# A change to a kernel

A Trainium2 kernel in raw Bass. Each change is traced through the code before it is run; then its result is given, and at the end why.

## The inputs

The reference program's inputs, by name, type and shape:

~~~text
L0_attn_x: float32 [16, 256, 128]
L0_attn_w_attn: float32 [128, 384]
L0_attn_b_attn: float32 [384]
L0_attn_w_proj: float32 [128, 128]
L0_attn_b_proj: float32 [128]
L0_ffn_router_w: float32 [128, 8]
L0_ffn_router_b: float32 [8]
L0_ffn_w1: float32 [8, 128, 1024]
L0_ffn_b1: float32 [8, 1024]
L0_ffn_w2: float32 [8, 512, 128]
L0_ffn_b2: float32 [8, 128]
L1_attn_Wq: float32 [128, 128]
L1_attn_Wk: float32 [128, 128]
L1_attn_Wv: float32 [128, 128]
L1_attn_Wo: float32 [128, 128]
L1_attn_gn_weight: float32 [128]
L1_attn_gn_bias: float32 [128]
L1_ffn_wqkv: float32 [2, 128, 1536]
L1_ffn_q_scale: float32 [2, 64]
L1_ffn_k_scale: float32 [2, 64]
L1_ffn_wo: float32 [2, 512, 128]
L1_ffn_ln_g: float32 [2, 128]
L1_ffn_ln_b: float32 [2, 128]
L1_ffn_w1: float32 [2, 128, 682]
L1_ffn_b1: float32 [2, 682]
L1_ffn_w2: float32 [2, 341, 128]
L1_ffn_b2: float32 [2, 128]
~~~

## The kernel

This version passes the check below. Parts that the changes do not touch are left out, as marked.

~~~python
import numpy as np
from contextlib import ExitStack
from dataclasses import dataclass
from typing import Callable
import concourse.bass as bass
from concourse import mybir
F32 = mybir.dt.float32
BF16 = mybir.dt.bfloat16
ACT = mybir.ActivationFunctionType
ALU = mybir.AluOpType
AX = mybir.AxisListType
P = 128
B, T = 16, 256
# ... lines 14 to 19 left out
EPS = 1e-5
# ... lines 21 to 35 left out
class Stage:
    sync: Callable
    tensor: Callable
    scalar: Callable
    vector: Callable
    gpsimd: Callable
    there: Callable
    free: Callable
def nothing(eng):
    pass
def in_one_block(nc, stages):
    with nc.Block() as block:
        @block.sync
        def _(sp):
            for st in stages:
                st.sync(sp)
        @block.tensor
        def _(pe):
            for st in stages:
                st.tensor(pe)
        @block.scalar
        def _(act):
            for st in stages:
                st.scalar(act)
        @block.vector
        def _(dve):
            for st in stages:
                st.vector(dve)
        @block.gpsimd
        def _(pool):
            for st in stages:
                st.gpsimd(pool)
def runs(u, total):
    return not isinstance(u, int) or 0 <= u < total
def is_first(u):
    return isinstance(u, int) and u == 0
def at_least(u, n):
    return not isinstance(u, int) or u >= n
def local_attention(nc, g, sem, room, layer, prev, turn=0, load_table=True, tail=None, head=None):
    U = B * CH
    S0, B0, H0 = turn * U, turn * B, turn * 16 * B
    wq, wo, tab = g.l1_wqkv[layer], g.l1_wo[layer], g.l1_tab[layer]
    qk_ps, qkT_ps, pt_ps, z_ps = g.bank[0], g.bank[1], g.bank[5], g.bank[7][:, 0:T]
    v_ps, ol = g.bank[2][:, 0:T], (g.bank[2][:, T:2 * T], g.bank[6][:, 0:T])
    s_ps, s_pair, ls = (g.bank[3], g.bank[4]), g.bank_pair3[:, :, 0:T], g.bank_pair3[:, :, T:T + 2]
    sq, t1, t2, t3, ss, lnn, rn, qk, v, hT = (room[x] for x in ("sq", "t1", "t2", "t3", "ss", "lnn", "rn", "qk", "v", "hT"))
    nm, rl, pr, pt, o0, oT = (room[x] for x in ("nm", "rl", "pr", "pt", "o0", "oT"))
    h_zero, proj_ready, sq_ready = sem("h_zero"), sem("proj_ready"), sem("sq_ready")
    h_there = [sem(f"h_there{k}") for k in range(2)]
    rotated, summed, ss_ready, ln_ready, rn_ready = sem("rotated"), sem("summed"), sem("ss_ready"), sem("ln_ready"), sem("rn_ready")
    scaled, turned, qk_ready, s_ready, nm_ready = sem("scaled"), sem("turned"), sem("qk_ready"), sem("s_ready"), sem("nm_ready")
    p_ready, rl_ready, normed, ptp_ready, pt_ready = sem("p_ready"), sem("rl_ready"), sem("normed"), sem("ptp_ready"), sem("pt_ready")
    vp_ready, v_ready, ol_ready, o0_ready, o_ready = sem("vp_ready"), sem("v_ready"), sem("ol_ready"), sem("o0_ready"), sem("o_ready")
    wo_ready, z_ready, masked = sem("wo_ready"), sem("z_ready"), sem("masked")
    mm = nc.tensor.matmul
    def tokens(x, b):
        return x[:, ds(b * T, T)] if not isinstance(b, int) else x[:, b * T:(b + 1) * T]
    def steps(i):
        for k in range(2):
            for j in range(CH):
                yield CH * (2 * i + k) + j, 2 * i + k, k, j
    def begins(s, only):
        return runs(s, U) and (s == only if only is not None else not (is_first(s) and head is not None))
    def others(engine, eng, s):
        if tail is not None and isinstance(s, int):
            for step, k in tail.get((engine, s), ()):
                if engine == "gpsimd":
                    eng.wait_ge(normed, S0 + min(s - 2, U))
                    eng.wait_ge(scaled, S0 + min(s, U))
                    eng.wait_ge(summed, S0 + min(s + 1, U))
                step(eng, k)
    def sync(sp):
        for b in range(B):
            z, h = tokens(g.z, b), hT[:, b % 2, :]
            if b % 2 == 0:
                prev.there(sp, b // 2)
            if b >= 2:
                sp.wait_ge(vp_ready, S0 + CH * (b - 1))
            sp.dma_start(h[0:64, :], z[0:64, :]).then_inc(h_there[b % 2], 16)
            sp.dma_start(h[64:P, 1:T], z[64:P, 0:T - 1]).then_inc(h_there[b % 2], 16)
# ... lines 116 to 122 stand in the diff
                if is_first(s):
                    if layer == 0:
                        pe.wait_ge(h_zero, turn // 2 + 1)
                    prev.free(pe, 0)
                    pe.wait_ge(g.late_loaded, 16)
                if at_least(s, 1):
                    pe.wait_ge(rotated, S0 + s)
                for t in range(2):
                    ins = mm(qk_ps[:, t * T:(t + 1) * T].rearrange("p (n c) -> p n c", n=2), hT[:, k, t * P:(t + 1) * P], wq[:, 0:2, j, :],
                             start=(t == 0), stop=(t == 1), skip_group_check=True)
                ins.then_inc(proj_ready, 1)
            if only is not None:
                continue
            u = s - 2
            if runs(u, U):
# ... lines 138 to 143 stand in the diff
                            r = slice(h * LD, (h + 1) * LD)
                            ins = mm(s_ps[h][w * WIN:(w + 1) * WIN, col:col + n], qk[r, j % 2, q0:q0 + WIN], qk[r, j % 2, T + k0:T + k0 + n],
                                     start=False, stop=True, skip_group_check=True)
                ins.then_inc(s_ready, 1)
            u = s - 4
            if runs(u, U):
                pe.wait_ge(g.late_loaded, 16)
                pe.wait_ge(pt_ready, S0 + u + 1)
                pe.wait_ge(v_ready, S0 + (s if not isinstance(s, int) else min(s, U)))
                if at_least(u, 1):
                    pe.wait_ge(o_ready, S0 + u)
                if is_first(u):
                    prev.free(pe, 6)
                for spans in (((0, P, 0), (0, P + WIN, 0)), ((P, P, 1), (P + WIN, WIN, 1))):
                    for r, (q0, n, tile) in enumerate(spans):
                        rows = slice(r * WIN, (r + 1) * WIN)
                        for h in range(2):
                            ins = mm(ol[r][h * LD:(h + 1) * LD, q0:q0 + n], v[rows, j, tile, h * LD:(h + 1) * LD], pt[rows, j % 2, h, q0:q0 + n],
                                     start=(q0 == 0), stop=True, skip_group_check=True)
                ins.then_inc(ol_ready, 1)
            u = s - 5
            if runs(u, U):
                c = (j - 5) % CH
                pe.wait_ge(o_ready, S0 + u + 1)
                if is_first(u):
                    prev.free(pe, 7)
# ... lines 170 to 186 stand in the diff
                if at_least(s, 1):
                    pe.wait_ge(v_ready, S0 + s)
                if at_least(s, 4):
                    pe.wait_ge(o0_ready, S0 + s - 3)
                for t in range(2):
                    ins = mm(v_ps[:, t * P:(t + 1) * P], hT[:, k, t * P:(t + 1) * P], wq[:, 2, j, :], start=(t == 0), stop=(t == 1), skip_group_check=True)
                ins.then_inc(vp_ready, 1)
            u = s - 1
            if runs(u, U):
                pe.wait_ge(scaled, S0 + u + 1)
                if is_first(u):
                    prev.free(pe, 1)
                if at_least(u, 1):
                    pe.wait_ge(qk_ready, S0 + u)
                for n in range(2):
# ... lines 202 to 207 stand in the diff
    def gpsimd(pool):
        def body(i):
            for s, b, k, j in steps(i):
                u = s - 3
                if runs(u, U):
                    pool.wait_ge(rl_ready, S0 + u + 1)
                    x = pr[:, (j - 3) % 2, :, :].rearrange("p h (t n) -> p (h t) n", t=2)
                    pool.tensor_tensor(x, x, rl[:, (j - 3) % 2, :, :].rearrange("p h t -> p (h t)").unsqueeze(2).to_broadcast([P, 4, P]), ALU.mult).then_inc(normed, 1)
                u = s - 1
                if runs(u, U):
                    pool.wait_ge(rn_ready, S0 + u + 1)
                    pool.wait_ge(summed, S0 + u + 1)
                    x = t3[:, (j - 1) % 2, :].rearrange("p (m d) -> p m d", m=8)
                    pool.tensor_tensor(x, x, rn[:, (j - 1) % 2, :].unsqueeze(2).to_broadcast([P, 8, LD]), ALU.mult).then_inc(scaled, 1)
                if runs(s, U):
                    pool.wait_ge(rotated, S0 + s + 1)
                    if at_least(s, 2):
                        pool.wait_ge(turned, S0 + s - 1)
                    pool.tensor_tensor(t3[:, j % 2, :], t1[:, j % 2, :], t2[:, j % 2, :], ALU.add).then_inc(summed, 1)
                others("gpsimd", pool, s)
        if layer == 0:
            pool.memset(hT[64:P, :, 0:1], 0.0).then_inc(h_zero, 1)
            pool.wait_ge(h_zero, turn // 2 + 1)
        rounds(pool, 1, B // 2 - 1, 2, body)
        pool.wait_ge(normed, S0 + U)
    def scalar_body(act, i, only=None):
        for s, b, k, j in steps(i):
            u = s - 2
            if only is None and runs(u, U):
                act.wait_ge(turned, S0 + u + 1)
# ... lines 238 to 249 stand in the diff
                    act.wait_ge(ss_ready, S0 + s - 1)
# ... lines 251 to 264 stand in the diff
                if at_least(u, 2):
                    act.wait_ge(o_ready, S0 + u - 1)
                act.activation(o0[:, j % 2, :], ol[0], ACT.Copy).then_inc(o0_ready, 1)
            u = s - 2
            if runs(u, U):
                act.wait_ge(nm_ready, S0 + u + 1)
                if at_least(u, 2):
                    act.wait_ge(ptp_ready, S0 + u - 1)
                for h in range(2):
                    for t in range(2):
                        ins = act.activation(pr[:, j % 2, h, t * P:(t + 1) * P], s_ps[h][:, t * P:(t + 1) * P], ACT.Exp,
                                             bias=nm[:, j % 2, h, t:t + 1], accum_out=ls[:, h, t:t + 1])
                ins.then_inc(p_ready, 1)
            if runs(s, U):
                act.wait_ge(vp_ready, S0 + s + 1)
                if at_least(s, 4):
                    act.wait_ge(ol_ready, S0 + s - 3)
                act.activation(v[:, j, :, :].rearrange("p a b -> p (a b)"), v_ps, ACT.Copy).then_inc(v_ready, 1)
            others("scalar", act, s)
    def scalar(act):
        if load_table:
            act.preload_act_table_set(LN_EXP)
        rounds(act, 1, B // 2, 1, lambda i: scalar_body(act, i))
# ... lines 288 to 311 stand in the diff
                dve.tensor_tensor(z, z_ps, z, ALU.add).then_inc(z_ready, 1)
            u = s - 2
            if only is None and runs(u, U):
                dve.wait_ge(s_ready, S0 + u + 1)
                dve.tensor_reduce(nm[:, j % 2, :, :], s_pair.rearrange("p h (t n) -> p h t n", t=2), AX.X, ALU.max, negate=True).then_inc(nm_ready, 1)
            if begins(s, only):
                if is_first(s):
                    dve.wait_ge(g.tabled, 8)
                dve.wait_ge(sq_ready, S0 + s + 1)
                if at_least(s, 2):
                    dve.wait_ge(summed, S0 + s - 1)
                dve.tensor_tensor(t1[:, j % 2, :], qk_ps, tab[:, 0, :], ALU.mult)
                halves = lambda x: x.rearrange("p (m a e) -> p m a e", m=8, a=2)
# ... lines 325 to 336 stand in the diff
    if head is not None:
        head["tensor"] = lambda pe: tensor_body(pe, 0, only=0)
        head["scalar"] = lambda act: scalar_body(act, 0, only=0)
        head["vector"] = lambda dve: vector_body(dve, 0, only=0)
    def there(eng, s):
        eng.wait_ge(z_ready, B0 + 2 * s + 2)
    def free(eng, bank):
        last = (rotated, qk_ready, o_ready, rl_ready, rl_ready, pt_ready, o_ready, z_ready)
        eng.wait_ge(last[bank], B0 + B if bank == 7 else S0 + U)
    return Stage(sync=sync, tensor=tensor, scalar=scalar, vector=vector, gpsimd=gpsimd, there=there, free=free)
IN_TAIL = {("gpsimd", 64): (0,), ("gpsimd", 65): (1,), ("gpsimd", 66): (2,), ("gpsimd", 67): (3,),
           ("tensor", 64): (0,), ("tensor", 66): (1,), ("tensor", 67): (2,), ("tensor", 68): (3,),
           ("scalar", 65): (0,), ("scalar", 67): (1,), ("scalar", 68): (2,), ("scalar", 69): (3,),
           ("vector", 69): (0,), ("vector", 70): (1,)}
def constants():
    f = {}
    eye = np.eye(P, dtype=np.float32)
    f["center"] = eye - np.float32(1 / P)
    f["mean"] = np.full((P, P), 1 / P, np.float32)
    ch = np.arange(P)
    f["tiny"] = np.tile(np.array([2.0 ** 20 * 1e-24, 10 * np.log(2.0), EPS, 0], np.float32), (P, 1))
    f["ones"] = np.ones((P, P), np.float32)
    pos = np.arange(T, dtype=np.float32)
    half = np.arange(0, LD, 2, dtype=np.float32)
    inv = (1.0 / np.float32(10000.0) ** (half / np.float32(LD))).astype(np.float32)
    ang = (pos[:, None] * inv[None]).astype(np.float32).astype(np.float64)
    base = ((half + 0.4 * LD) / (1.4 * LD)).astype(np.float64)
    power = (pos - T // 2) / float(WIN // 2)
    sc = base[None] ** power[:, None].astype(np.float64)
    e = np.arange(LD) % (LD // 2)
    sign = np.where(np.arange(LD) < LD // 2, -1.0, 1.0)[None]
    c, s, x = np.cos(ang)[:, e], np.sin(ang)[:, e] * sign, sc[:, e]
    by_tile = lambda m: m.reshape(2, P, LD).transpose(1, 0, 2)
    f["l1_base"] = np.stack([np.stack([by_tile(m * x * 8.0), by_tile(m / x)], 2) for m in (c, s)], 1)
    d8 = ch % SD
    inv8 = (1.0 / np.float32(10000.0) ** (np.arange(0, SD, 2, dtype=np.float32) / np.float32(SD))).astype(np.float32)
    ang8 = (pos[:, None] * inv8[None]).astype(np.float32).astype(np.float64)
    c, s = np.cos(ang8)[:, d8 // 2].T, np.sin(ang8)[:, d8 // 2].T * np.where(d8 % 2 == 0, -1.0, 1.0)[:, None]
    r8 = SD ** -0.5
    f["l0_tab"] = np.stack([np.concatenate([c * r8, c], 1), np.concatenate([s * r8, s], 1)], 1)
    c, s = np.cos(ang8)[:, d8 % 4].T, np.sin(ang8)[:, d8 % 4].T * np.where(d8 < 4, -1.0, 1.0)[:, None]
    gam = 1.0 - 2.0 ** (-5.0 - (ch // SD)[:, None])
    up, down = gam ** pos[None].astype(np.float64) * r8, gam ** -pos[None].astype(np.float64)
    f["r1_tab"] = np.stack([np.concatenate([c * up, c * down], 1), np.concatenate([s * up, s * down], 1)], 1)
    f["head_center"] = eye - (ch[:, None] // SD == ch[None] // SD) / SD
    f["head_mean"] = (ch[:, None] // SD == ch[None] // SD) / SD
    b = {}
    b["before"] = (ch[:, None] < ch[None]).astype(np.float32)
    b["ones16"] = np.ones((P, P), np.float32)
    b["ident"] = eye
    f["ident32"] = eye
    seen = np.triu(np.ones((P, P)))
    f["tri_01"] = np.concatenate([seen, seen], 1)
    f["own8"] = (ch[:, None] % 32 // SD == np.arange(4)[None]).astype(np.float32)
    b["tri_q"] = np.concatenate([1 - seen.T, np.zeros((P, P)), 1 - seen.T], 1) * -FAR
    f["spare"] = N + 1 + np.arange(BLOCKS)[None] * P + np.arange(P)[:, None]
    f["row_of"] = np.arange(P)[:, None] * TILES
    f["tile_of"] = np.tile(1 + np.arange(TILES), (P, 1))
    f["row_in_block"] = np.tile(np.arange(P), (P, 1))
    f["below8"] = np.tile((np.arange(EX)[None] < np.arange(EX)[:, None]).reshape(1, -1), (P, 1))
    f["down8"] = np.tile(8.0 - np.arange(8), (P, 1))
    f["block_of"] = np.tile(np.arange(BLOCKS), (P, 1))
    q, n = np.arange(P)[:, None], np.arange(P)[None]
    own_first = np.where((q < WIN) & (n >= WIN), P + q - n, q - n)
    b["band_q"] = np.where((np.concatenate([q - n, own_first], 1) >= 0) & (np.concatenate([q - n, own_first], 1) <= WIN), 0, MASKED)
    f = {k: np.ascontiguousarray(v.reshape(P, -1), np.float32) for k, v in f.items()}
    b = {k: v.reshape(P, -1) for k, v in b.items()}
    return f, b
def layer_norm(nc, g, sem, room, src, dst, center, mean, shift=False, gain=None, bias=None, load=None, prev=None, load_table=True, turn=0, shifted=0, gained=0, feed=None, banks=((0, 1, 2, 3), (4, 5)), within=None, then=None):
    W = 2 * T
    U = N // W
    NB, VB = len(banks[0]), len(banks[1])
    LAG = 2
    FED = 4
    S0, SH0, G0 = turn * U, shifted * U, gained * U
    sq, lnv, rstd = (room[x] for x in ("norm_sq", "norm_lnv", "norm_rstd"))
    h_zero, h_low, h_ready, c_ready, sq_ready = sem("h_zero"), sem("h_low"), sem("h_ready"), sem("c_ready"), sem("sq_ready")
    var_ready, ln_ready, r_ready, normed_ready, done = sem("var_ready"), sem("ln_ready"), sem("r_ready"), sem("normed_ready"), sem("done")
    cb, vb = ([g.bank[k] for k in ks] for ks in banks)
    begun = dict(tensor=0, scalar=0, vector=0, gpsimd=0)
# ... lines 417 to 440 left out
    def tensor_step(pe, s):
# ... lines 442 to 457 left out
        if u >= 0:
            pe.wait_ge(sq_ready, S0 + u + 1)
            if u < VB and prev is not None:
                prev.free(pe, banks[1][u])
            if u >= VB:
                pe.wait_ge(ln_ready, S0 + u - VB + 1)
            nc.tensor.matmul(vb[u % VB], mean, sq[:, u % NB, :], start=True, stop=True).then_inc(var_ready, 1)
# ... lines 465 to 471 left out
    def scalar_step(act, s):
        u = s - LAG
        if u >= 0:
# ... lines 475 to 477 left out
            act.activation(lnv[:, u % 2, :], vb[u % VB], ACT.Ln, bias=g.tiny[:, 2:3]).then_inc(ln_ready, 1)
        if s < U:
# ... lines 480 to 482 left out
            act.activation(sq[:, s % NB, :], cb[s % NB], ACT.Square).then_inc(sq_ready, 1)
        if u >= 0:
            act.wait_ge(ln_ready, S0 + u + 1)
            if u >= NB:
                act.wait_ge(normed_ready, S0 + u - NB + 1)
            act.activation(rstd[:, u % NB, :], lnv[:, u % 2, :], ACT.Exp, scale=-0.5).then_inc(r_ready, 1)
# ... lines 489 to 495 left out
    def vector_step(dve, u):
# ... lines 497 to 500 left out
        if gain is not None:
            dve.wait_ge(normed_ready, S0 + u + 1)
            dve.tensor_scalar(part(dst, u), part(dst, u), gain, bias, ALU.mult, ALU.add).then_inc(done, 1)
# ... lines 504 to 513 left out
        for (engine, at), ks in within["when"].items():
# ... lines 515 to 518 left out
    def free(eng, bank):
        if bank in banks[0]:
            eng.wait_ge(normed_ready, S0 + U - NB + banks[0].index(bank) + 1)
        elif bank in banks[1]:
            eng.wait_ge(ln_ready, S0 + U - VB + banks[1].index(bank) + 1)
        elif feed is not None:
            feed.free(eng, bank)
        elif prev is not None:
            prev.free(eng, bank)
    return Stage(sync=sync, tensor=tensor, scalar=scalar, vector=vector, gpsimd=gpsimd, there=there, free=free)
def gated_ffn(nc, g, sem, room, layer, last, prev, turn=0, then=None):
    W = 2 * T
    U = N // W
    NC = len(HCH)
    S0 = turn * U
# ... lines 534 to 543 left out
    def tensor(pe):
        def body(i):
            for j in range(2):
                s = 2 * i + j
                if runs(s, U):
                    prev.there(pe, s)
                    for c, (c0, n) in enumerate(HCH):
                        if is_first(s):
# ... lines 552 to 573 left out
    def scalar(act):
        def body(i):
            for j in range(2):
                s = 2 * i + j
                if runs(s, U):
                    for c, (c0, n) in enumerate(HCH):
                        act.wait_ge(up_ready, NC * S0 + NC * s + c + 1)
                        act.activation(gl[0:n, c, :], bank(s, c, 1)[0:n], ACT.Gelu, bias=b1[0:n, NC + c:NC + c + 1]).then_inc(gl_ready, 1)
# ... lines 582 to 585 left out
    def vector(dve):
        def body(i):
            for j in range(2):
                s = 2 * i + j
                if runs(s, U):
                    for c, (c0, n) in enumerate(HCH):
# ... lines 592 to 594 left out
                        dve.scalar_tensor_tensor(y[0:n, j, c, :], bank(s, c, 0)[0:n], b1[0:n, c:c + 1], gl[0:n, c, :], ALU.add, ALU.mult).then_inc(y_ready, 1)
# ... lines 596 to 598 left out
                if runs(u, U):
                    dve.wait_ge(down_ready, S0 + u + 1)
                    dve.scalar_tensor_tensor(part(g.z, u), g.bank[down_bank[1 - j]], b2, part(g.z, u), ALU.add, ALU.add).then_inc(z_ready, 1)
                    if last:
                        dve.wait_ge(z_ready, S0 + u + 1)
                        dve.scalar_tensor_tensor(part(g.x, u), part(g.z, u), 0.5, part(g.x, u), ALU.mult, ALU.add).then_inc(x_ready, 1)
# ... lines 605 to 607 left out
    def free(eng, bank):
        if bank in down_bank:
            eng.wait_ge(z_ready, S0 + U - 1 + down_bank.index(bank))
        else:
            eng.wait_ge(y_ready, NC * S0 + NC * U)
# ... lines 613 to 621 left out
def store(nc, g, x_out, stored, prev):
    W = 2 * T
# ... lines 624 to 629 left out
def layers(nc, g, begin, late, l0_tab, r1_tab, x_out, stored):
    W = 2 * T
    with ExitStack() as ctx:
# ... lines 633 to 645 left out
        att = dict(sq=[2, 2 * T], t1=[2, 2 * T], t2=[2, 2 * T], t3=[2, 2 * T], ss=[2, 8], lnn=[2, 8], rn=[2, 8], qk=[2, 2 * T], v=[CH, 2, P],
                   nm=[2, 2, 2], rl=[2, 2, 2], pr=[2, 2, T], pt=[2, 2, T], o0=[2, T], oT=[2, T], hT=[2, T], y=[2, len(HCH), W])
        ret = dict(hT=[T], turn=[2 * T], qk=[2, 2 * T], kz=[2, 4, T], vm=[2, 2, 4 * (P + SD)], vn=[P], kt=[P], st=[2, P], t1=[2 * T], t2=[2 * T])
        norm = dict(norm_sq=[4, W], norm_lnv=[2, W], norm_rstd=[4, W])
        moe = dict(sq=[4, W], lnv=[2, W], rstd=[4, W], room=[TILES * P])
# ... lines 651 to 661 left out
        ss_room.update(carve(space, dict(pr=[4, 2, TRI]))[0])
# ... lines 663 to 668 left out
        def half(prev, n, feed):
# ... lines 670 to 672 left out
            for l in range(2):
                tail = dict(when=IN_TAIL)
                out.append(local_attention(nc, g, of("att"), room, l, out[-1], turn=2 * n + l, load_table=False, tail=tail, head=heads[l]))
                out.append(layer_norm(nc, g, of("norm"), room, g.z, g.hn, g.center, g.mean, shift=True, gain=g.l1_gain[:, l:l + 1], bias=g.l1_bias[:, l:l + 1],
# ... lines 677 to 682 left out
        stages.append(small_head_softmax(nc, g, of("ss"), ss_room, g.l0_w.rearrange("p (n c) -> p n c", n=3), l0_tab, g.l0_qkv_b, stages[-1],
# ... lines 684 to 691 left out
        stages.append(layer_norm(nc, g, of("norm"), room, g.hn, g.hn, g.head_center, g.head_mean, gain=g.r1_gain, bias=g.r1_bias,
# ... lines 693 to 703 left out
def project_residual(nc, g, sem, w, bias, banks, prev, turn):
    W = 2 * T
    S0 = turn * (N // W)
# ... lines 707 to 716 left out
    def vector(dve, s):
        dve.wait_ge(out_ready, S0 + s + 1)
        if bias is None:
            dve.tensor_tensor(part(g.x, s), g.bank[banks[s % 2]], part(g.x, s), ALU.add).then_inc(x_ready, 1)
        else:
            dve.scalar_tensor_tensor(part(g.x, s), g.bank[banks[s % 2]], bias, part(g.x, s), ALU.add, ALU.add).then_inc(x_ready, 1)
    def there(eng, s):
        eng.wait_ge(x_ready, S0 + s + 1)
    def free(eng, bank):
        if bank in banks:
            eng.wait_ge(x_ready, S0 + N // W - 1 + banks.index(bank))
        else:
            prev.free(eng, bank)
# ... lines 730 to 733 left out
def small_head_softmax(nc, g, sem, room, w, tab, bias, prev, room_free):
    U = B * EACH
    SLOTS = 4
    head_ps, ol = g.bank[0], g.bank[1][:, 0:T]
    s_ps = ((g.bank[2], g.bank[3]), (g.bank[4], g.bank[5]))
    pt_ps = (g.bank[6], g.bank[7])
    hT, xb, turn, qk, qz, vm, nm, ls, rl, pr = (room[x] for x in ("hT", "xb", "turn", "qk", "qz", "vm", "nm", "ls", "rl", "pr"))
    pt = g.z[:, 0:SLOTS * 2 * TRI].rearrange("p (s h n) -> p s h n", s=SLOTS, h=2)
    t1, t2 = (g.z[:, 8 * TRI + n * 2 * T:8 * TRI + (n + 1) * 2 * T] for n in range(2))
    names = ("v_zero", "h_ready", "proj_ready", "xb_ready", "vp_ready", "v_ready", "swapped", "turned", "qk_ready", "qz_ready",
             "s_ready", "nm_ready", "p_ready", "rl_ready", "normed", "pt_ready", "pt_low", "pt_high", "pv_ready", "out_ready")
    (v_zero, h_ready, proj_ready, xb_ready, vp_ready, v_ready, swapped, turned, qk_ready, qz_ready,
     s_ready, nm_ready, p_ready, rl_ready, normed, pt_ready, pt_low, pt_high, pv_ready, out_ready) = (sem(x) for x in names)
# ... lines 747 to 758 left out
    def tensor(pe):
        def project(b):
            if at_least(b, 1):
                pe.wait_ge(v_ready, b)
            if is_first(b):
# ... lines 764 to 776 left out
        def body(i):
            for s, b, k, e in steps(i):
# ... lines 779 to 799 left out
                if runs(u, U):
                    kk, ee = place(k, e, 3)
                    pe.wait_ge(normed, u + 1)
                    if is_first(u):
# ... lines 804 to 808 left out
                    for h in range(2):
                        for c in range(3):
                            ins = nc.tensor.transpose(pt_ps[h][:, c * P:(c + 1) * P], pr[:, ee % SLOTS, h, c * P:(c + 1) * P], g.ident32)
                    ins.then_inc(pt_ready, 1)
                u = s - 5
                if e % 2 and runs(u, U):
# ... lines 815 to 818 left out
                    if ee == 0:
                        pe.wait_ge(v_ready, b + 1)
                        if is_first(u):
# ... lines 822 to 824 left out
                    for q0, col, n, kt in ((0, 0, T, 0), (P, T, P, 1)):
                        for q in range(4):
                            cs = slice(32 * q, 32 * q + 32)
                            ins = mm(ol[cs, q0:q0 + n], vm[:, kk, kt, jj * P + 32 * q:jj * P + 32 * q + 32], pt[:, (ee + q // 2) % SLOTS, q % 2, col:col + n],
# ... lines 829 to 833 left out
    def gpsimd(pool):
        def carry(b):
            if at_least(b, 1):
                pool.wait_ge(vp_ready, b)
            if is_first(b):
# ... lines 839 to 843 left out
        def total(b, k):
# ... lines 845 to 847 left out
            pool.tensor_tensor(qk[:, k, :], t1[:, :], t2[:, :], ALU.add).then_inc(qk_ready, 1)
            pool.wait_ge(qk_ready, b + 1)
        def body(i):
            for s, b, k, e in steps(i):
                u = s - 1
                if runs(u, U):
                    kk, ee = place(k, e, 1)
                    pool.wait_ge(rl_ready, u + 1)
                    for t, (c0, c1) in enumerate(((0, P), (P, TRI))):
                        x = pr[:, ee % SLOTS, :, c0:c1]
                        ins = pool.tensor_tensor(x, x, rl[:, ee % 2, t, :].unsqueeze(2).to_broadcast([P, 2, c1 - c0]), ALU.mult)
                    ins.then_inc(normed, 1)
# ... lines 860 to 870 left out
    def scalar(act):
        act.wait_ge(v_zero, 1)
        def biased(b):
# ... lines 874 to 876 left out
            for n in range(2):
                cs = slice(n * T, (n + 1) * T)
                ins = act.activation(xb[:, cs], head_ps[:, cs], ACT.Identity, bias=bias[:, n:n + 1])
# ... lines 880 to 889 left out
        def body(i):
            for s, b, k, e in steps(i):
                u = s - 1
                if runs(u, U):
                    kk, ee = place(k, e, 1)
                    act.wait_ge(nm_ready, u + 1)
                    for t, (c0, c1) in enumerate(((0, P), (P, TRI))):
                        for h in range(2):
                            x = pr[:, ee % SLOTS, h, c0:c1]
                            ins = act.activation(x, x, ACT.Exp, scale=-1.0, bias=nm[:, ee % 2, t, h:h + 1], accum_out=ls[:, ee % 2, t, h:h + 1])
                    ins.then_inc(p_ready, 1)
# ... lines 901 to 905 left out
                if e == 4 and runs(b - 1, B):
                    act.wait_ge(pv_ready, 4 * b)
                    act.activation(tokens(g.hn, b - 1), ol, ACT.Identity, bias=bias[:, 2:3]).then_inc(out_ready, 1)
                u = s - 3
                if runs(u, U):
                    kk, ee = place(k, e, 3)
                    act.wait_ge(pt_ready, u + 1)
                    if at_least(u, 4):
                        act.wait_ge(pv_ready, 4 * of(b, e, 3) + ee // 2 - 1)
                    act.activation(pt[:, ee % SLOTS, 1, :], pt_ps[1][:, 0:TRI], ACT.Copy).then_inc(pt_high, 1)
# ... lines 916 to 918 left out
    def vector(dve):
# ... lines 920 to 934 left out
        def body(i):
            for s, b, k, e in steps(i):
                if runs(s, U):
# ... lines 938 to 942 left out
                    if at_least(s, 2):
                        dve.wait_ge(p_ready, s - 1)
                    if at_least(s, 4):
                        dve.wait_ge(pt_ready, s - 3)
                    for t, (c0, c1) in enumerate(((0, P), (P, TRI))):
                        for h in range(2):
                            ins = dve.tensor_tensor_reduce(pr[:, e % SLOTS, h, c0:c1], s_ps[e % 2][h][:, c0:c1], g.tri_q[:, c0:c1], -1.0, FAR,
                                                           ALU.add, ALU.min, nm[:, e % 2, t, h:h + 1])
                    ins.then_inc(nm_ready, 1)
                u = s - 1
                if runs(u, U):
                    kk, ee = place(k, e, 1)
                    dve.wait_ge(p_ready, u + 1)
                    if at_least(u, 2):
                        dve.wait_ge(normed, u - 1)
                    dve.reciprocal(rl[:, ee % 2, :, :], ls[:, ee % 2, :, :]).then_inc(rl_ready, 1)
                u = s - 3
                if runs(u, U):
                    kk, ee = place(k, e, 3)
                    dve.wait_ge(pt_ready, u + 1)
                    if at_least(u, 4):
                        dve.wait_ge(pv_ready, 4 * of(b, e, 3) + ee // 2 - 1)
                    dve.tensor_copy(pt[:, ee % SLOTS, 0, :], pt_ps[0][:, 0:TRI]).then_inc(pt_low, 1)
# ... lines 966 to 984 left out
    def free(eng, bank):
        last = ((turned, B), (out_ready, B), (nm_ready, U), (nm_ready, U), (nm_ready, U), (nm_ready, U), (pt_low, U), (pt_high, U))
        eng.wait_ge(*last[bank])
    return Stage(sync=nothing, tensor=tensor, scalar=scalar, vector=vector, gpsimd=gpsimd, there=there, free=free)
def retention(nc, g, sem, room, w, tab, prev, room_free):
    ROUNDS = 2
# ... lines 991 to 993 left out
    ol = (g.bank[2], g.bank[7])
    hT, turn, qk, kz, vm, vn, kt, st, t1, t2 = (room[x] for x in ("hT", "turn", "qk", "kz", "vm", "vn", "kt", "st", "t1", "t2"))
    pr = g.z[:, :].rearrange("p (r j q n) -> p r j q n", r=ROUNDS, j=2, q=4)
    names = ("v_zero", "h_ready", "proj_ready", "vp_ready", "v_ready", "turned", "t2_ready", "qk_ready", "kz_ready", "ktp_ready", "kt_ready",
             "stp_ready", "st_ready", "s_ready", "p_ready", "last_there", "p_last", "pv_ready", "ol_ready", "out_ready")
    (v_zero, h_ready, proj_ready, vp_ready, v_ready, turned, t2_ready, qk_ready, kz_ready, ktp_ready, kt_ready,
     stp_ready, st_ready, s_ready, p_ready, last_there, p_last, pv_ready, ol_ready, out_ready) = (sem(x) for x in names)
# ... lines 1001 to 1007 left out
    def tensor(pe):
        def project(b):
            if at_least(b, 1):
                pe.wait_ge(turned, b)
            if is_first(b):
# ... lines 1013 to 1019 left out
        def values(b):
            pe.wait_ge(h_ready, b + 1)
            if is_first(b):
# ... lines 1023 to 1028 left out
        def keys_by_token(b, k):
            pe.wait_ge(qk_ready, b + 1)
            pe.wait_ge(v_ready, b + 1)
            nc.tensor.transpose(kt_ps, qk[:, k, T:T + P], g.ident32).then_inc(ktp_ready, 1)
# ... lines 1033 to 1035 left out
        def body(i):
            for s, b, k, r in steps(i):
                if r == 0 and runs(b, B):
                    keys_by_token(b, k)
                if runs(b, B):
                    pe.wait_ge(kz_ready, 4 * b + 2 * r + 2)
                    if is_first(s):
                        for bank in range(3, 7):
                            prev.free(pe, bank)
                    if at_least(s, 1):
                        pe.wait_ge(p_ready, 2 * s)
# ... lines 1047 to 1058 left out
                if runs(bb, B):
                    pe.wait_ge(p_ready, 2 * s)
# ... lines 1061 to 1067 left out
                    for jl in range(2):
                        jj = 2 * rr + jl
                        for t in range(2):
                            for q in range(4):
                                ins = mm(ol[kk][32 * q:32 * q + 32, t * P:(t + 1) * P], vm[:, kk, t, jj * P + 32 * q:jj * P + 32 * q + 32],
                                         pr[:, rr, jl, q, t * P:(t + 1) * P], start=(jj == 0 and t == 0), stop=False, skip_group_check=True)
                        ins.then_inc(pv_ready, 1)
                    if rr == 1:
                        pe.wait_ge(st_ready, bb + 1)
                        mm(ol[kk][:, P:T], st[:, kk, :], qk[:, kk, P:T], start=False, stop=True, skip_group_check=True).then_inc(ol_ready, 1)
# ... lines 1078 to 1085 left out
    def gpsimd(pool):
        def carry(b):
            if at_least(b, 1):
                pool.wait_ge(vp_ready, b)
            if is_first(b):
# ... lines 1091 to 1095 left out
        def rotate(b, k):
# ... lines 1097 to 1101 left out
            pool.tensor_tensor(qk[:, k, :], t1[:, :], t2[:, :], ALU.add).then_inc(qk_ready, 1)
            pool.wait_ge(qk_ready, b + 1)
        def last_group(s, r):
            pool.wait_ge(last_there, s + 1)
            x = pr[:, r, :, 3, :]
# ... lines 1107 to 1125 left out
    def scalar(act):
# ... lines 1127 to 1135 left out
        def keys(b, k, jj):
# ... lines 1137 to 1139 left out
            act.activation(kz[:, k, jj, :], qk[:, k, T:2 * T], ACT.Copy, scale=g.own8[:, jj:jj + 1]).then_inc(kz_ready, 1)
# ... lines 1141 to 1145 left out
        def last_group(s, r):
# ... lines 1147 to 1149 left out
            act.activation(pr[:, r, :, 3, :], s_ps_last.rearrange("p (j n) -> p j n", j=2), ACT.Copy).then_inc(last_there, 1)
        def body(i):
            for s, b, k, r in steps(i):
# ... lines 1153 to 1156 left out
                if r == 0 and runs(b - 1, B):
                    act.wait_ge(ol_ready, b)
                    act.activation(tokens(g.hn, b - 1), ol[1 - k][:, 0:T], ACT.Copy).then_inc(out_ready, 1)
# ... lines 1160 to 1168 left out
    def vector(dve):
# ... lines 1170 to 1175 left out
        def state(b, k):
# ... lines 1177 to 1179 left out
            dve.scalar_tensor_tensor(st[:, k, :], st_ps, float(SD), g.head_mean, ALU.mult, ALU.mult).then_inc(st_ready, 1)
        def body(i):
            for s, b, k, r in steps(i):
                if runs(b, B):
# ... lines 1184 to 1186 left out
                    for jl in range(2):
                        dve.tensor_tensor(pr[:, r, jl, 0:3, :], g.bank_trio3[:, :, jl * T:(jl + 1) * T], g.tri_01.unsqueeze(1).to_broadcast([P, 3, T]), ALU.mult).then_inc(p_ready, 1)
# ... lines 1189 to 1197 left out
    def free(eng, bank):
        last = {0: (turned, B), 1: (st_ready, B), 2: (out_ready, B), 6: (last_there, 2 * B), 7: (out_ready, B)}
        eng.wait_ge(*last.get(bank, (p_ready, 4 * B)))
# ... lines 1201 to 1204 left out
def norm_and_route(nc, g, sem, sb, turn, begin=None, feed=None):
    W = 2 * T
    U = N // W
# ... lines 1208 to 1215 left out
    S0, G0, ONE = (turn - 1) * U, (turn - 1) * len(GROUPS), turn - 1
    FED = (3, 6, 8)
    loads, arrived, rest_there = begin if begin is not None else (None, None, nothing)
    sq, lnv, rstd = sb("sq", [P, 4, W]), sb("lnv", [P, 2, W]), sb("rstd", [P, 4, W])
# ... lines 1220 to 1235 left out
    names = ("c_ready", "sq_ready", "var_ready", "ln_ready", "r_ready", "normed_ready", "xt_ps", "xt_ready", "logits_ready", "logged",
             "onehot_ready", "taken_ready", "rank_ready", "rank_read", "low_ready", "row_ready", "last_row_ready", "count_ready", "in_block_ready", "by_row", "by_tile", "ids_ps",
             "step", "table_ready", "ids_ready", "targets_ready")
    (c_ready, sq_ready, var_ready, ln_ready, r_ready, normed_ready, xt_ps, xt_ready, logits_ready, logged,
# ... lines 1240 to 1254 left out
    def tensor(pe):
        mm = nc.tensor.matmul
        for s in range(U + 5):
# ... lines 1258 to 1270 left out
            if 0 <= u < U:
                pe.wait_ge(sq_ready, S0 + u + 1)
                if u < 2 and feed is not None:
                    feed.free(pe, NB + u)
                if u >= 2:
                    pe.wait_ge(ln_ready, S0 + u - 1)
                mm(vb[u % 2], g.mean, sq[:, u % 4, :], start=True, stop=True).then_inc(var_ready, 1)
            u = s - 3
            if 0 <= u < U:
# ... lines 1280 to 1288 left out
                for k in range(PER):
                    t = PER * u + k
                    ins = nc.tensor.transpose(xt_bank[:, k * P:(k + 1) * P], g.hn[:, t * P:(t + 1) * P], g.ident32)
# ... lines 1292 to 1326 left out
    def scalar(act):
        if begin is not None:
            act.preload_act_table_set(LN_EXP)
        for s in range(U + 4):
# ... lines 1331 to 1335 left out
            if 0 <= u < U:
# ... lines 1337 to 1339 left out
                act.activation(lnv[:, u % 2, :], vb[u % 2], ACT.Ln, bias=g.tiny[:, 2:3]).then_inc(ln_ready, 1)
            if s < U:
# ... lines 1342 to 1344 left out
                act.activation(sq[:, s % 4, :], cb[s % NB], ACT.Square).then_inc(sq_ready, 1)
            if 0 <= u < U:
                act.wait_ge(ln_ready, S0 + u + 1)
                if u >= 4:
                    act.wait_ge(normed_ready, S0 + u - 3)
                act.activation(rstd[:, u % 4, :], lnv[:, u % 2, :], ACT.Exp, scale=-0.5).then_inc(r_ready, 1)
        for c in range(TILES // CHUNK):
            act.wait_ge(in_block_ready, ONE * (TILES // CHUNK) + c + 1)
            ts = slice(c * CHUNK, (c + 1) * CHUNK)
            act.activation(counted[:, ts, 0, :], in_block[:, ts, :], ACT.Copy, scale=g.row_of[:, 0:1]).then_inc(by_row, 1)
    def vector(dve):
# ... lines 1356 to 1360 left out
        def choose(n):
# ... lines 1362 to 1368 left out
            dve.tensor_tensor(lg, lg_ps[:, 0:k, :], each(g.router_b), ALU.add).then_inc(logged, 1)
            dve.wait_ge(logged, G0 + n + 1)
            link(dve.reduce_max(top[:, 0:k], lg, AX.X))
            link(dve.tensor_tensor(sc, lg, one(top[:, 0:k]), ALU.is_equal))
            link(dve.tensor_tensor(sc, sc, each(g.down8), ALU.mult))
            link(dve.reduce_max(top2[:, 0:k], sc, AX.X))
            dve.tensor_tensor(onehot[:, t0:t1, :], sc, one(top2[:, 0:k]), ALU.is_equal).then_inc(onehot_ready, 1)
            link(dve.tensor_tensor(count[:, 0:k, :], sc, one(top2[:, 0:k]), ALU.is_equal))
            link(dve.reduce_sum(added[:, :], count[:, 0:k, :].rearrange("p t e -> p e t"), AX.X))
            dve.tensor_tensor(taken[:, n + 1, :], taken[:, n, :], added[:, :], ALU.add).then_inc(taken_ready, 1)
            dve.wait_ge(taken_ready, G0 + n + 1)
        def place(n):
# ... lines 1381 to 1386 left out
            link(dve.reduce_sum(pos[:, t0:t1], total[:, 0:k, :], AX.X))
# ... lines 1388 to 1390 left out
            dve.scalar_tensor_tensor(low[:, t0:t1], whole[:, t0:t1], -float(P), pos[:, t0:t1], ALU.mult, ALU.add).then_inc(low_ready, 1)
        def first_blocks():
            dve.wait_ge(count_ready, ONE + 1)
            link(dve.tensor_scalar(full[:, :], count_ps, float(P - 1), None, ALU.add))
# ... lines 1395 to 1398 left out
            link(dve.reduce_sum(begins[:, :], below[:, :, :], AX.X))
            dve.tensor_tensor(ends[:, :], begins[:, :], full[:, :], ALU.add)
            link(dve.tensor_tensor(total[:, :, :], onehot[:, :, :], begins[:, :].unsqueeze(1).to_broadcast([P, TILES, EX]), ALU.mult))
            link(dve.reduce_sum(high[:, :], total[:, :, :], AX.X))
# ... lines 1403 to 1420 left out
        link(dve.tensor_tensor(high[:, :], high[:, :], whole[:, :], ALU.add))
# ... lines 1422 to 1431 left out
        link(dve.reduce_sum(owned[:, :], owner[:, :, :], AX.X))
        link(dve.tensor_scalar(owned[:, :], owned[:, :], float(EX - 1), None, ALU.min))
        dve.tensor_copy(g.block_expert[:, :], owned[:, :]).then_inc(table_ready, 1)
        dve.wait_ge(ids_ps, ONE + 1)
        link(dve.reduce_sum(found[:, :], id_ps.rearrange("p a s -> p s a"), AX.X))
        dve.tensor_scalar(g.ids[:, :], found[:, :], -1.0, 0.0, ALU.add, ALU.max).then_inc(ids_ready, 1)
        link(dve.scalar_tensor_tensor(empty[:, :], found[:, :], 0.0, g.spare, ALU.is_equal, ALU.mult))
        dve.scalar_tensor_tensor(g.targets[:, :], found[:, :], -1.0, empty[:, :], ALU.add, ALU.add).then_inc(targets_ready, 1)
# ... lines 1440 to 1457 left out
def experts(nc, g, sem, turn, prev, listed, aimed):
    WC = FH // P
    U = N // (2 * T)
    UP, DOWN = 2 * FH + 2 * WC, FH + P
    DEEP, LAG = 4, 7
    S0 = (turn - 1) * BLOCKS
# ... lines 1464 to 1498 left out
    def tensor(pe):
# ... lines 1500 to 1505 left out
        for s in range(BLOCKS + 2):
            if s < BLOCKS:
# ... lines 1508 to 1510 left out
                nc.tensor.transpose(g.bank[0][:, 0:P], xb[:, s % DEEP, :], g.ident32).then_inc(xT_ps, 1)
# ... lines 1512 to 1530 left out
    def scalar(act):
# ... lines 1532 to 1540 left out
        for s in range(BLOCKS + 1):
# ... lines 1542 to 1547 left out
            if u >= 0:
# ... lines 1549 to 1552 left out
                for c in range(WC):
                    at = 2 * FH + WC + c
                    ins = act.activation(sg[:, m, c * P:(c + 1) * P], g_ps[m][:, c * P:(c + 1) * P], ACT.Sigmoid, bias=w_up[u % 3][:, at:at + 1])
# ... lines 1556 to 1558 left out
    def vector(dve):
# ... lines 1560 to 1562 left out
        for s in range(BLOCKS + 3):
            u, m = s - 3, (s - 3) % 2
            if u >= 0:
# ... lines 1566 to 1568 left out
                dve.tensor_tensor(out[:, u % DEEP, :], down_ps[m][:, 0:P], w_down[m][:, FH:DOWN], ALU.add).then_inc(out_ready, 1)
            u, m = s - 1, (s - 1) % 2
            if 0 <= u < BLOCKS:
# ... lines 1572 to 1577 left out
                for c in range(WC):
                    cs = slice(c * P, (c + 1) * P)
                    ins = dve.scalar_tensor_tensor(y[:, m, cs], a_ps[m][:, cs], w_up[u % 3][:, 2 * FH + c:2 * FH + c + 1], sg[:, m, cs], ALU.add, ALU.mult)
# ... lines 1581 to 1585 left out
def collect(nc, g, sem, turn, prev):
    Q = TILES // 4
    S0 = (turn - 1) * Q
# ... lines 1589 to 1596 left out
    def tensor(pe, q):
# ... lines 1598 to 1600 left out
        for k in range(4):
            ins = nc.tensor.transpose(g.bank[banks[q % 2]][:, k * P:(k + 1) * P], yt[:, 4 * q + k, :], g.ident32)
        ins.then_inc(turned, 1)
    def vector(dve, q):
        dve.wait_ge(turned, S0 + q + 1)
        x = g.x[:, q * 4 * P:(q + 1) * 4 * P]
        dve.scalar_tensor_tensor(x, g.bank[banks[q % 2]], 0.5, x, ALU.mult, ALU.add).then_inc(x_ready, 1)
    def there(eng, q):
        eng.wait_ge(x_ready, S0 + q + 1)
    def free(eng, bank):
        if bank in banks:
            eng.wait_ge(x_ready, S0 + Q - 1 + banks.index(bank))
# ... lines 1613 to 1626 left out
FIRST = ("center", "mean", "tiny")
COMMON = tuple(k for k in WEIGHTS if k not in EARLY + LATE)
def program(nc, x_in, common_in, early_in, late_in, const_in, const16_in, x_out):
    f, b = constants()
    f, b = ({k: v.shape[1] for k, v in c.items()} for c in (f, b))
    with ExitStack() as ctx:
# ... lines 1633 to 1643 left out
        g.tiny = c32["tiny"]
# ... lines 1645 to 1649 left out
        g.before, g.ones16 = c16["before"], c16["ones16"]
        g.ident32 = c32["ident32"]
# ... lines 1652 to 1684 left out
        psum = ctx.enter_context(nc.psum_tensor("psum", [P, 8, 512], F32))
        g.bank = [psum[:, k, :] for k in range(8)]
# ... lines 1687 to 1801 left out
~~~

## The check

Each version is built for the chip and then run in the instruction-level simulator with its race detector on. The run must end, and the outputs must be finite and agree with the reference within bounds. A version can fail by a data race, a semaphore race, a deadlock, NaN or inf, wrong values, a read of memory that it has not written, or a refusal by the build. The simulator fills memory that was never written with NaN and refuses most reads of bytes that still belong to an earlier tile.

## Change 1, to the kernel above

~~~diff
--- before.py
+++ after.py
@@ -116,7 +116,7 @@
     def tensor_body(pe, i, only=None):
         for s, b, k, j in steps(i):
             if not isinstance(s, int):
-                for n in (1, 3, 4):
+                for n in (1, 2, 3, 4):
                     pe.compute_val(S0 + s - n)
             if begins(s, only):
                 pe.wait_ge(h_there[k], H0 + 32 * (i + 1))
@@ -138,6 +138,8 @@
                 pe.wait_ge(g.late_loaded, 16)
                 pe.wait_ge(qk_ready, S0 + u + 1)
                 pe.wait_ge(masked, S0 + u + 1)
+                if at_least(u, 1):
+                    pe.wait_ge(rl_ready, S0 + u)
                 for w, q0, spans in ((0, 0, ((0, 0, WIN),)), (1, LD, ((0, 0, P),)), (0, P, ((P, P, WIN), (P + WIN, WIN, WIN))), (1, P + LD, ((P, P, P),))):
                     for col, k0, n in spans:
                         for h in range(2):
@@ -170,17 +172,6 @@
                 if c == 0 and at_least(u, CH):
                     pe.wait_ge(z_ready, B0 + b - 1)
                 mm(z_ps, wo[:, c, :], oT[:, (j - 5) % 2, :], start=(c == 0), stop=(c == CH - 1), skip_group_check=True).then_inc(wo_ready, 1)
-            u = s - 3
-            if runs(u, U):
-                pe.wait_ge(normed, S0 + u + 1)
-                if is_first(u):
-                    prev.free(pe, 5)
-                if at_least(u, 1):
-                    pe.wait_ge(pt_ready, S0 + u)
-                for h in range(2):
-                    for t in range(2):
-                        ins = nc.tensor.transpose(pt_ps[:, h * T + t * P:h * T + (t + 1) * P], pr[:, (j - 3) % 2, h, t * P:(t + 1) * P], g.ident32)
-                ins.then_inc(ptp_ready, 1)
             if runs(s, U):
                 if is_first(s):
                     prev.free(pe, 2)
@@ -202,6 +193,17 @@
                     for t in range(2):
                         ins = nc.tensor.transpose(qkT_ps[:, n * T + t * P:n * T + (t + 1) * P], t3[:, (j - 1) % 2, t * T + n * P:t * T + (n + 1) * P], g.ident32)
                 ins.then_inc(turned, 1)
+            u = s - 3
+            if runs(u, U):
+                pe.wait_ge(normed, S0 + u + 1)
+                if is_first(u):
+                    prev.free(pe, 5)
+                if at_least(u, 1):
+                    pe.wait_ge(pt_ready, S0 + u)
+                for h in range(2):
+                    for t in range(2):
+                        ins = nc.tensor.transpose(pt_ps[:, h * T + t * P:h * T + (t + 1) * P], pr[:, (j - 3) % 2, h, t * P:(t + 1) * P], g.ident32)
+                ins.then_inc(ptp_ready, 1)
             others("tensor", pe, s)
     def tensor(pe):
         rounds(pe, 1, B // 2, 1, lambda i: tensor_body(pe, i))
@@ -238,12 +240,22 @@
                 if at_least(u, 2):
                     act.wait_ge(s_ready, S0 + u - 1)
                 act.activation(qk[:, j % 2, :], qkT_ps, ACT.Copy).then_inc(qk_ready, 1)
+            u = s - 1
+            if only is None and runs(u, U):
+                act.wait_ge(ss_ready, S0 + u + 1)
+                act.activation(lnn[:, (j - 1) % 2, :], ss[:, (j - 1) % 2, :], ACT.Ln, scale=float(2 ** 20), bias=g.tiny[:, 0:1]).then_inc(ln_ready, 1)
             u = s - 4
             if only is None and runs(u, U):
                 act.wait_ge(ptp_ready, S0 + u + 1)
                 if at_least(u, 2):
                     act.wait_ge(ol_ready, S0 + u - 1)
                 act.activation(pt[:, j % 2, :, :].rearrange("p h n -> p (h n)"), pt_ps, ACT.Copy).then_inc(pt_ready, 1)
+            u = s - 1
+            if only is None and runs(u, U):
+                act.wait_ge(ln_ready, S0 + u + 1)
+                if at_least(u, 2):
+                    act.wait_ge(scaled, S0 + u - 1)
+                act.activation(rn[:, (j - 1) % 2, :], lnn[:, (j - 1) % 2, :], ACT.Exp, scale=-0.5, bias=g.tiny[:, 1:2]).then_inc(rn_ready, 1)
             if begins(s, only):
                 act.wait_ge(proj_ready, S0 + s + 1)
                 if at_least(s, 2):
@@ -251,14 +263,6 @@
                 act.activation(sq[:, j % 2, :], qk_ps, ACT.Square).then_inc(sq_ready, 1)
             if only is not None:
                 continue
-            u = s - 1
-            if runs(u, U):
-                act.wait_ge(ss_ready, S0 + u + 1)
-                act.activation(lnn[:, (j - 1) % 2, :], ss[:, (j - 1) % 2, :], ACT.Ln, scale=float(2 ** 20), bias=g.tiny[:, 0:1]).then_inc(ln_ready, 1)
-                act.wait_ge(ln_ready, S0 + u + 1)
-                if at_least(u, 2):
-                    act.wait_ge(scaled, S0 + u - 1)
-                act.activation(rn[:, (j - 1) % 2, :], lnn[:, (j - 1) % 2, :], ACT.Exp, scale=-0.5, bias=g.tiny[:, 1:2]).then_inc(rn_ready, 1)
             u = s - 4
             if runs(u, U):
                 act.wait_ge(ol_ready, S0 + u + 1)
@@ -288,24 +292,32 @@
     band = g.band_q.unsqueeze(1).to_broadcast([P, 2, BAND])
     def vector_body(dve, i, only=None):
         for s, b, k, j in steps(i):
+            u = s - 1
+            if only is None and runs(u, U):
+                dve.wait_ge(sq_ready, S0 + u + 1)
+                if at_least(u, 2):
+                    dve.wait_ge(ln_ready, S0 + u - 1)
+                dve.tensor_reduce(ss[:, (j - 1) % 2, :], sq[:, (j - 1) % 2, :].rearrange("p (m d) -> p m d", m=8), AX.X, ALU.add).then_inc(ss_ready, 1)
+            u = s - 2
+            if only is None and runs(u, U):
+                if is_first(u):
+                    prev.free(dve, 3)
+                    prev.free(dve, 4)
+                if at_least(u, 1):
+                    dve.wait_ge(p_ready, S0 + u)
+                dve.tensor_copy(s_pair, band).then_inc(masked, 1)
             u = s - 3
             if only is None and runs(u, U):
                 dve.wait_ge(p_ready, S0 + u + 1)
                 if at_least(u, 2):
                     dve.wait_ge(normed, S0 + u - 1)
                 dve.reciprocal(rl[:, (j - 3) % 2, :, :], ls).then_inc(rl_ready, 1)
-            u = s - 2
+            u = s - 5
             if only is None and runs(u, U):
-                if is_first(u):
-                    prev.free(dve, 3)
-                    prev.free(dve, 4)
-                dve.tensor_copy(s_pair, band).then_inc(masked, 1)
-            u = s - 1
-            if only is None and runs(u, U):
-                dve.wait_ge(sq_ready, S0 + u + 1)
+                dve.wait_ge(o0_ready, S0 + u + 1)
                 if at_least(u, 2):
-                    dve.wait_ge(ln_ready, S0 + u - 1)
-                dve.tensor_reduce(ss[:, (j - 1) % 2, :], sq[:, (j - 1) % 2, :].rearrange("p (m d) -> p m d", m=8), AX.X, ALU.add).then_inc(ss_ready, 1)
+                    dve.wait_ge(wo_ready, S0 + u - 1)
+                dve.tensor_tensor(oT[:, (j - 5) % 2, :], ol[1], o0[:, (j - 5) % 2, :], ALU.add).then_inc(o_ready, 1)
             if only is None and j == 1 and runs(b - 2, B):
                 dve.wait_ge(wo_ready, S0 + CH * (b - 1))
                 z = tokens(g.z, b - 2)
@@ -325,12 +337,6 @@
                 dve.tensor_tensor(halves(t2[:, j % 2, :]), halves(qk_ps)[:, :, ::-1, :], halves(tab[:, 1, :]), ALU.mult).then_inc(rotated, 1)
             if only is not None:
                 continue
-            u = s - 4
-            if runs(u, U):
-                dve.wait_ge(o0_ready, S0 + u + 1)
-                if at_least(u, 2):
-                    dve.wait_ge(wo_ready, S0 + u - 1)
-                dve.tensor_tensor(oT[:, j % 2, :], ol[1], o0[:, j % 2, :], ALU.add).then_inc(o_ready, 1)
             others("vector", dve, s)
     def vector(dve):
         rounds(dve, 1, B // 2, 1, lambda i: vector_body(dve, i))
~~~

### Trace

1. Hunks in order.
- H1: `compute_val` list gains n=2; register values only.
- H2: the score matmuls (banks 3, 4) gain `pe.wait_ge(rl_ready, S0 + u)`, u=s-2.
- H3/H4: the `pr` transposes into `pt_ps` (bank 5; `normed`, `pt_ready`, `ptp_ready`) move to the end of the PE step.
- H5/H6: ScalarE Ln (`ss`→`lnn`) and Exp (`lnn`→`rn`) of u=s-1 move ahead of Square; the `pt` copy sits between them.
- H7: VectorE order becomes ss reduce (s-1), band copy (s-2, new `p_ready` wait), reciprocal (s-3), `oT` add (now s-5, slot (j-5)%2).
- H8: the old `oT` add at u=s-4 goes.

2. New orders in step s. A count of n means unit n-1 is done.
- PE: proj(s), scores(s-2), ol(s-4), wo(s-5), v(s), qkT(s-1), ptT(s-3).
- ACT: qk(s-2), Ln(s-1), pt(s-4), rn(s-1), sq(s), o0(s-4), Exp(s-2), vcopy(s).
- DVE: ss(s-1), mask(s-2), recip(s-3), oT(s-5), z, nm(s-2), t1/t2(s).
- Pool: norm(s-3), scale(s-1), sum(s).

3. Is there a wait cycle within step s? Take s=10, S0=0.
- DVE ss(9) needs `sq_ready` 10 and `ln_ready` 8, mask(8) needs `p_ready` 8, recip(7) needs `p_ready` 8 and `normed` 6; all come from earlier steps.
- oT(5) needs `o0_ready` 6 (ACT step 9) and `wo_ready` 4 (PE step 8).
- PE proj(10) needs `rotated` 10 (DVE step 9). scores(8) needs qk(8), whose `turned` 9 came in PE step 9, plus mask(8) and `rl_ready` 8, which is recip(7).
- ol(6) needs `pt_ready` 7, ACT pt(6), behind Ln(9), which needs only ss(9); ptT(6) closed PE step 9. It also needs `o_ready` 6, oT(5), which waits on nothing of PE step 10.
- wo(5) needs the same count. v(10) needs `o0_ready` 7, o0(6), which follows ol(6) and sq(10).
- qkT(9) needs scale(9), behind norm(7) and rn(9); rn needs `scaled` 8 from step 9. ptT(7) needs `normed` 8 and `pt_ready` 7.
- nm(8) follows scores(8), Exp(8) follows nm(8) and `ptp_ready` 7, vcopy(10) follows v(10).
Every chain ends in step 9 or earlier, so the steady step advances.

4. The z add. At j==1, s=CH(b)+1, it waits `wo_ready` CH(b-1), the unit s-CH-2. IN_TAIL starts at 64, consistent with U=B·CH=64 and CH=4; the constant itself is left out. Unit s-6 is wo of PE step s-1. PE's `z_ready` wait for c==0 falls at j=1, same step: it follows oT(s-5) and z on DVE, neither blocked by wo(s-5). No cycle.

5. First and last trips. oT(0) runs at s=5, with wo(0) and ol(1). oT(63) runs at s=68. `rounds` is left out; PE already runs wo(63) at s=68 and DVE's last z add (b-2=15, b=17, j=1) is at s=69, so DVE reaches 68. With `only=0` all moved blocks carry `only is None` or sit behind `continue`. Whether the peeled and looped range of `rounds` suits `at_least` cannot be read; the shifted block has a smaller u than before, and `rounds(dve, 1, ...)` suggests a loop from i=1, s=8, u=3, which meets `at_least(u, 2)` and `runs`.

6. Tail. The tail steps on PE now follow ptT(s-3) and on DVE follow t1/t2; the keys 64 to 70 are unchanged. The vector tail starts at 69, after oT(63). Pool's tail waits (`normed` s-2, `scaled`, `summed`) are its own counts. The tail bodies are mostly left out.

7. `oT` slots. o0(u) is written as `o0[:, j % 2]` at step u+4, slot u%2 for CH=4; at step u+5, (j-5)%2 is u%2 again; u=5 gives s=10, j=2, slot 1. wo reads `oT[:, (j - 5) % 2]`, the same slot. `ol[1]` (bank 6) is overwritten by ol(u+1) only after `o_ready` u+1. `o0` reuse waits `o_ready` u-1. oT has one PSUM input, legal.

8. Banks 3 and 4: `s_pair` is columns 0:256, `ls` is columns 256:258 of the same banks. Mask(8) overwrites scores that Exp(7) reads; the wait that used to sit on the reciprocal before it is replaced by `p_ready` ≥ 8. nm(7) read them on DVE, and Exp(7) waited on `nm_ready` 8, so that is ordered too. Mask then recip are both DVE, disjoint columns. Scores(8) could formerly rely on `masked` coming after recip; the PSUM — Partial Sum Buffer page of the Trainium skill says two engines on one bank × quadrant collide even on disjoint columns. The new `rl_ready` ≥ 8 wait keeps PE off until recip(7) is complete. Exp(8) writes `ls` after nm(8), scores(8), recip(7): ordered by semaphores. For u=0 no reciprocal of this stage precedes, and `prev.free(dve, 3/4)` stays.

9. Bank 2: `v_ps` columns 0:256, `ol[0]` columns 256:512. ol(6) waits `v_ready` 10 (vcopy(9) done) and `o_ready` 6, which implies o0(5) done. v(10) waits o0(6) and vcopy(9). ol(7) waits vcopy(10). `start=True` of v clears bank bits only after ol(6) is complete and read. Did v rely on the removed transposes' waits (`normed` s-2, `pt_ready` s-3)? v touches `hT`, `wq`, bank 2 only; ol(s-4) already waited `pt_ready` s-3.

10. qkT(9) now precedes ptT(7): it reads `t3` after `scaled` 10 and writes bank 1 after `qk_ready` 9, its own waits. Does anything infer `ptp` from `turned`? qk copy and Pool's `t3` add use `turned` for bank 1 and `t3` only. `pr` slot 1: Exp(9) waits `ptp_ready` 8, ptT(7). `nm` slot: nm(8) overwrites what Exp(6) read; DVE has waited `p_ready` 8. `rl` slot: `normed` u-1 stays.

11. `sq`, `ss`, `lnn`, `rn`, `t1`, `t2`.
- Square(10) waits `ss_ready` 9; ss(9) waits `ln_ready` 8.
- Ln(9) overwrites the `lnn` slot rn(7) read, same engine. ACT has waited `scaled` 7 at rn(8), only scale(6). But Ln(9) sits after qk(8), which waited `turned` 9, behind `scaled` 9, behind `rn_ready` 9: rn(8) and rn(7) are complete.
- rn(9) waits `ln_ready` 10 and `scaled` 8.
- Bank 0: t1/t2(10) wait `sq_ready` 11; proj(11) waits `rotated` 11. Ln and rn touch SBUF only.
- Bank 5: pt(6) waits `ptp_ready` 7; ptT(7) waits `pt_ready` 7; the `pt` slot waits `ol_ready` 5.

12. Early steps of `lnn` across turns: Ln(0) and Ln(1) have no qk chain that far, but wait `ss_ready`, behind Square, proj and `prev` chains of a whole intervening stage. End of stage: `there` and `free` use unchanged counts; bank 6 frees on `o_ready` U, still reached.

13. Build. H1 adds one register value, S0+s-2, which the new wait uses. No new buffers, shapes or operands. The register budget is not printed, and the Trainium skill does not say what it is.

14. Weighing. No cycle and no unordered access was found. The riskiest new access is the reciprocal's read of `ls` in banks 3 and 4 after the mask, against the score matmuls; `pe.wait_ge(rl_ready, S0 + u)` closes it. Residual risk lies in PE registers and the unprinted tail steps. The forecast is a pass.

Verdict before the run: it passes the check (chance of passing: 77 in 100).

### Result

The version passed the check. It also gave the right result on a Trainium2 chip.

## Why change 1 passed

A near version failed with a data race:

~~~text
PsumBankConflict: PSUM bank conflict (core 0): PE WRITE(psum) and the earlier DVE READ(psum) both use PSUM bank 3, partitions 0-31, and nothing orders them: the earlier instruction is DVE instruction #2127 and engine PE is only synchronized with DVE instructions through #2126.
Prior Instruction I-17774 : DVE Reciprocal wait:S[att_p_ready]>=1 out=[dt.float32@space_set+6200:[[12864, 128], [1, 4]]] in=[dt.float32@psum_set+1792:[[4096, 128], [512, 2], [1, 2]]]  update:S[att_rl_ready]++1
[cut]
~~~

From that version to this one:

~~~diff
--- before.py
+++ after.py
@@ -117,5 +117,5 @@
         for s, b, k, j in steps(i):
             if not isinstance(s, int):
-                for n in (1, 3, 4):
+                for n in (1, 2, 3, 4):
                     pe.compute_val(S0 + s - n)
             if begins(s, only):
@@ -139,4 +139,6 @@
                 pe.wait_ge(qk_ready, S0 + u + 1)
                 pe.wait_ge(masked, S0 + u + 1)
+                if at_least(u, 1):
+                    pe.wait_ge(rl_ready, S0 + u)
                 for w, q0, spans in ((0, 0, ((0, 0, WIN),)), (1, LD, ((0, 0, P),)), (0, P, ((P, P, WIN), (P + WIN, WIN, WIN))), (1, P + LD, ((P, P, P),))):
                     for col, k0, n in spans:
~~~

The riskiest place is PSUM banks 3 and 4, which hold both the scores (`s_pair`, columns 0:256) and the row sums (`ls`, columns 256:258). In the old VectorE order the reciprocal that reads `ls` came before `dve.tensor_copy(s_pair, band).then_inc(masked, 1)`, so the score matmuls' wait on `masked` also covered the reciprocal. The change puts the band copy first, and `masked` no longer covers it. The added `pe.wait_ge(rl_ready, S0 + u)` holds the matmuls of unit u until the reciprocal of unit u-1 has completed.

The near version lacks that wait. Its message names the reciprocal (waits `att_p_ready>=1`, increments `att_rl_ready`, reads 2 columns in each of two banks) and a PE write to bank 3. PE is synchronized through #2126, the instruction just before the reciprocal #2127, which by the code is the band copy. The PE instruction is cut; it is likely a score matmul of unit 1.

The rule comes from the Trainium skill, PSUM — Partial Sum Buffer: two engines on one bank and quadrant collide even on disjoint columns, with an error status and wrong reads. The message agrees. The near version on a chip: not run.

The trace in hindsight. The forecast was right. Step 8 decided it: it saw that `masked` no longer follows the reciprocal and that the `rl_ready` wait replaces that order. One slip in step 3: "rn needs `scaled` 8 from step 9" is off by one, since a count of 8 means scale(7), which Pool runs in step 8; "Every chain ends in step 9 or earlier" still holds. One slip in step 12: Ln(1) does have the qk chain, since it follows qk(0), which waits on `turned`, behind `scaled`, behind `rn_ready` of unit 0; only Ln(0) lacks it. Neither slip touches the verdict. Steps 4, 5, 6, 12 and 13 rested on left-out lines: CH=4 inferred from `IN_TAIL`, `rounds`, the tail bodies, the intervening stage and the register budget. The successful build and run settle the register and tail doubts for this kernel.

To carry over. When instructions on one engine are reordered in raw Bass, list each semaphore whose meaning covered an instruction that used to precede its increment, and check that every other engine touching the same PSUM bank and quadrant, even on disjoint columns, still waits for that instruction.
